# Phase 3 rebuilt as a deeper software pipeline: shared step and iteration helpers, with all five engines' per-iteration order rewritten

A Trainium2 kernel in raw Bass, reviewed for correctness before it was run.

## The reference

~~~python
import numpy as np
import jax
import jax.numpy as jnp
def _softmax(x, axis=-1):
    return jax.nn.softmax(x, axis=axis)
def _gelu(x):
    return jax.nn.gelu(x, approximate=True)
def _silu(x):
    return jax.nn.silu(x)
def _sigmoid(x):
    return jax.nn.sigmoid(x)
def _layernorm(x, axis=-1, eps=1e-05):
    m = jnp.mean(x, axis=axis, keepdims=True)
    v = jnp.var(x, axis=axis, keepdims=True)
    return (x - m) / jnp.sqrt(v + eps)
def _scatter_add(tgt, idx, src, axis=0):
    return tgt.at[idx].add(src)
def _segment_sum(src, seg, n):
    return jax.ops.segment_sum(src, seg, n)
kernel_name = 'mk_seq_postln_d1_jaxref_r4_0ec9a3'
def setup_inputs(seed: int=0):
    np.random.seed(seed)
    _w = jnp.asarray
    def _L0_attn_setup():
        import jax, jax.numpy as jnp
        import numpy as np
        NUM_HEADS = 32
        MAX_BIAS_LENGTH = 256
        ROPE_BASE = 10000.0
        def _rope_cos_sin(seq_len, head_dim, dtype):
            half = head_dim // 2
            inv_freq = 1.0 / ROPE_BASE ** (jnp.arange(0, half, dtype=jnp.float32) / half)
            t = jnp.arange(seq_len, dtype=jnp.float32)
            freqs = jnp.outer(t, inv_freq)
            return (jnp.cos(freqs).astype(dtype), jnp.sin(freqs).astype(dtype))
        def _apply_rope(x, cos, sin):
            half = x.shape[-1] // 2
            x1, x2 = (x[..., :half], x[..., half:])
            c = cos[None, :, None, :]
            s = sin[None, :, None, :]
            return jnp.concatenate([x1 * c - x2 * s, x1 * s + x2 * c], axis=-1)
        key = jax.random.key(seed)
        ks = jax.random.split(key, 7)
        B, S, Dm = (2, 512, 512)
        std = 1.0 / np.sqrt(Dm)
        return {'hidden_states': jax.random.normal(ks[0], (B, S, Dm), jnp.float32), 'Wq': jax.random.normal(ks[1], (Dm, Dm), jnp.float32) * std, 'Wk': jax.random.normal(ks[2], (Dm, Dm), jnp.float32) * std, 'Wv': jax.random.normal(ks[3], (Dm, Dm), jnp.float32) * std, 'Wo': jax.random.normal(ks[4], (Dm, Dm), jnp.float32) * std, 'learnable_bias': jax.random.normal(ks[5], (NUM_HEADS, MAX_BIAS_LENGTH), jnp.float32) * 0.001, 'softmax_offset': jnp.zeros((NUM_HEADS,), jnp.float32)}
    _L0_attn_in = _L0_attn_setup()
    def _L0_ffn_setup():
        import jax, jax.numpy as jnp
        import numpy as np
        BLOCK = 32
        FP4_MAX = 6.0
        FP4_EMAX = 2.0
        def _quant_dequant_mxfp4(x):
            shape = x.shape
            xb = x.reshape(*shape[:-1], shape[-1] // BLOCK, BLOCK)
            amax = jnp.max(jnp.abs(xb), axis=-1, keepdims=True)
            exp = jnp.floor(jnp.log2(jnp.maximum(amax, jnp.finfo(x.dtype).tiny))) - FP4_EMAX
            scale = jnp.where(amax > 0, jnp.exp2(exp), jnp.ones_like(amax))
            q = jnp.clip(xb / scale, -FP4_MAX, FP4_MAX)
            aq = jnp.abs(q)
            lsb = jnp.where(aq < 2.0, 0.5, jnp.where(aq < 4.0, 1.0, 2.0))
            qr = jnp.round(q / lsb) * lsb
            return (qr * scale).reshape(shape)
        key = jax.random.key(seed)
        k1, k2, k3 = jax.random.split(key, 3)
        B, S, K, N = (4, 512, 512, 512)
        inp = jax.random.normal(k1, (B, S, K), dtype=jnp.float32)
        weight = jax.random.normal(k2, (N, K), dtype=jnp.float32) * (1.0 / np.sqrt(K))
        bias = jax.random.normal(k3, (N,), dtype=jnp.float32) * 0.02
        return {'input': inp, 'weight': weight, 'bias': bias}
    _L0_ffn_in = _L0_ffn_setup()
    _d = {'L0_attn_hidden_states': _L0_attn_in['hidden_states'], 'L0_attn_Wq': _L0_attn_in['Wq'], 'L0_attn_Wk': _L0_attn_in['Wk'], 'L0_attn_Wv': _L0_attn_in['Wv'], 'L0_attn_Wo': _L0_attn_in['Wo'], 'L0_attn_learnable_bias': _L0_attn_in['learnable_bias'], 'L0_attn_softmax_offset': _L0_attn_in['softmax_offset'], 'L0_ffn_weight': _L0_ffn_in['weight'], 'L0_ffn_bias': _L0_ffn_in['bias']}
    _x0 = _d['L0_attn_hidden_states']
    _d['L0_attn_hidden_states'] = jax.random.normal(jax.random.fold_in(jax.random.key(seed), 1), (4, 1024, 512), dtype=_x0.dtype)
    del _x0
    return _d
def reference(L0_attn_hidden_states, L0_attn_Wq, L0_attn_Wk, L0_attn_Wv, L0_attn_Wo, L0_attn_learnable_bias, L0_attn_softmax_offset, L0_ffn_weight, L0_ffn_bias):
    def _L0_attn_ref(hidden_states, Wq, Wk, Wv, Wo, learnable_bias, softmax_offset):
        import jax, jax.numpy as jnp
        import numpy as np
        NUM_HEADS = 32
        MAX_BIAS_LENGTH = 256
        ROPE_BASE = 10000.0
        def _rope_cos_sin(seq_len, head_dim, dtype):
            half = head_dim // 2
            inv_freq = 1.0 / ROPE_BASE ** (jnp.arange(0, half, dtype=jnp.float32) / half)
            t = jnp.arange(seq_len, dtype=jnp.float32)
            freqs = jnp.outer(t, inv_freq)
            return (jnp.cos(freqs).astype(dtype), jnp.sin(freqs).astype(dtype))
        def _apply_rope(x, cos, sin):
            half = x.shape[-1] // 2
            x1, x2 = (x[..., :half], x[..., half:])
            c = cos[None, :, None, :]
            s = sin[None, :, None, :]
            return jnp.concatenate([x1 * c - x2 * s, x1 * s + x2 * c], axis=-1)
        B, S, Dm = hidden_states.shape
        H = NUM_HEADS
        D = Dm // H
        scale = D ** (-0.5)
        q = (hidden_states @ Wq.T).reshape(B, S, H, D)
        k = (hidden_states @ Wk.T).reshape(B, S, H, D)
        v = (hidden_states @ Wv.T).reshape(B, S, H, D)
        cos, sin = _rope_cos_sin(S, D, q.dtype)
        q = _apply_rope(q, cos, sin)
        k = _apply_rope(k, cos, sin)
        q = q.transpose(0, 2, 1, 3)
        k = k.transpose(0, 2, 1, 3)
        v = v.transpose(0, 2, 1, 3)
        scores = jnp.einsum('bhid,bhjd->bhij', q, k) * scale
        i = jnp.arange(S)[:, None]
        j = jnp.arange(S)[None, :]
        diag = i - j
        causal = diag >= 0
        in_band = causal & (diag < MAX_BIAS_LENGTH)
        bias = jnp.where(in_band, learnable_bias[:, jnp.clip(diag, 0, MAX_BIAS_LENGTH - 1)], 0.0)
        scores = scores + bias[None]
        scores = jnp.where(causal[None, None], scores, -jnp.inf)
        off = softmax_offset[None, :, None]
        m = jnp.maximum(jnp.max(scores, axis=-1), off)
        p = jnp.exp(scores - m[..., None])
        denom = jnp.sum(p, axis=-1) + jnp.exp(off - m)
        out = jnp.einsum('bhij,bhjd->bhid', p, v) / denom[..., None]
        out = out.transpose(0, 2, 1, 3).reshape(B, S, Dm)
        return out @ Wo.T
    def _L0_ffn_ref(input, weight, bias):
        import jax, jax.numpy as jnp
        import numpy as np
        BLOCK = 32
        FP4_MAX = 6.0
        FP4_EMAX = 2.0
        def _quant_dequant_mxfp4(x):
            shape = x.shape
            xb = x.reshape(*shape[:-1], shape[-1] // BLOCK, BLOCK)
            amax = jnp.max(jnp.abs(xb), axis=-1, keepdims=True)
            exp = jnp.floor(jnp.log2(jnp.maximum(amax, jnp.finfo(x.dtype).tiny))) - FP4_EMAX
            scale = jnp.where(amax > 0, jnp.exp2(exp), jnp.ones_like(amax))
            q = jnp.clip(xb / scale, -FP4_MAX, FP4_MAX)
            aq = jnp.abs(q)
            lsb = jnp.where(aq < 2.0, 0.5, jnp.where(aq < 4.0, 1.0, 2.0))
            qr = jnp.round(q / lsb) * lsb
            return (qr * scale).reshape(shape)
        orig_shape = input.shape
        a = _quant_dequant_mxfp4(input.reshape(-1, orig_shape[-1]))
        w = _quant_dequant_mxfp4(weight)
        out = jnp.einsum('mk,nk->mn', a, w) + bias
        return out.reshape(*orig_shape[:-1], weight.shape[0])
    x = L0_attn_hidden_states
    x = _layernorm(x + _L0_attn_ref(x, L0_attn_Wq, L0_attn_Wk, L0_attn_Wv, L0_attn_Wo, L0_attn_learnable_bias, L0_attn_softmax_offset), axis=-1)
    x = _layernorm(x + _L0_ffn_ref(x, L0_ffn_weight, L0_ffn_bias), axis=-1)
    return x
_drawn_inputs = setup_inputs
def setup_inputs(seed=0):
    import zlib
    import numpy as np
    out = dict(_drawn_inputs(seed))
    spreads = {'L0_attn_softmax_offset': (0.0, 2.0)}
    factors = {'L0_attn_learnable_bias': 175.54, 'L0_ffn_bias': 4.037}
    for name, (base, spread) in spreads.items():
        noise = np.random.default_rng([zlib.crc32(name.encode()), seed]).standard_normal(out[name].shape)
        drawn = base * np.exp(spread * noise) if base else spread * noise
        out[name] = jnp.asarray(drawn.astype(out[name].dtype))
    for name, factor in factors.items():
        out[name] = (out[name] * factor).astype(out[name].dtype)
    return out
~~~

## The kernel before

This version passed the check below.

Parts that the change does not touch are left out, as marked.

~~~python
from contextlib import ExitStack
import numpy as np
import concourse.bass as bass
from concourse import mybir
FP32 = mybir.dt.float32
FP32R = mybir.dt.float32r
BF16 = mybir.dt.bfloat16
I32 = mybir.dt.int32
ALU = mybir.AluOpType
ACT = mybir.ActivationFunctionType
AX = mybir.AxisListType
P = 128
B, S, DM = 4, 1024, 512
H, D = 32, 16
HALF = D // 2
BIAS = 256
HG = 4
G = H // HG
TOK = B * S
NK = DM // P
CH = 512
NCH = S // CH
NB = S // P
BAND = 3 * P
EXT = 512
PARTS = 3
STACK = 6 * D
ROWS = STACK + PARTS
VW = 2 * D
NEG = -1.0e30
LOWEST = -3.0e38
EPS = 1.0e-5
QBLK = 32
TINY = 2.0 ** -124
Q_PART = (0, 0, 0, 1, 1, 2)
K_DMAS = ((0, 3), (3, 2), (5, 1))
TILES = [(c, J) for c in range(NCH) for J in range(4 * (c + 1))]
NT = len(TILES)
NU = 2 * NT
T_OF_CHUNK = (4, NT)
# ... lines 41 to 48 left out
BANDED = [T for T in range(NT) if band_cols(T)[1]]
NBAND = len(BANDED)
# ... lines 51 to 60 left out
MAX_UNITS = max_units()
NMU = len(MAX_UNITS)
NM = HG * NMU
AHEAD = 2
SPREAD = 22
def units_behind(u):
    return range(min(NM, NM * u // SPREAD), min(NM, NM * (u + 1) // SPREAD))
PV_LEFT, EVAC_LEFT, OT_LEFT = 1, 2, 5
EVAC_0, OT_0, MT = 10, 12, 23
MISC = {}
for _b in range(B):
    if _b:
        MISC[(_b - 1, "O1")] = len(MISC)
    MISC[(_b, "O0")] = len(MISC)
    MISC[(_b, "M")] = len(MISC)
    if _b == B - 1:
        MISC[(_b, "O1")] = len(MISC)
NMISC = len(MISC)
def misc_before(g, b, kind, last):
    skipped = sum(last and (bb, "M") in MISC and MISC[(bb, "M")] < MISC[(b, kind)]
                  for bb in range(B - AHEAD, B))
    return g * NMISC + AHEAD + MISC[(b, kind)] - skipped
def ahead(g, b, k=AHEAD):
    return (g, b + k) if b + k < B else (g + 1, b + k - B)
def ring(base, k, depth):
    return base + max(k - depth + 1, 0)
FIRST = 1
W3 = 2
N3 = TOK // P // W3
def build(nc, hT, h, wqT, wkT, wvT, woT, bias, bias_rev, offset, wff, bff, cos, sin, out):
    ctx = ExitStack()
    with ctx:
        def sb(name, shape, dt=FP32):
            return ctx.enter_context(nc.sbuf_tensor(name, shape, dt))
        def sem(name):
            return ctx.enter_context(nc.semaphore(name))
        def dram(name, shape, dt):
            return nc.dram_tensor(name, shape, dt).ap()
        q_parts = dram("q_parts", [PARTS, D, H, TOK], BF16)
        k_parts = dram("k_parts", [PARTS, D, H, TOK], BF16)
        v_dram = dram("v_dram", [TOK, H * VW], FP32)
        ext_dram = dram("ext_dram", [H, EXT], FP32)
        extk_dram = dram("extk_dram", [H, EXT], FP32)
        extr_dram = dram("extr_dram", [2, H, EXT], FP32)
        toep_q = dram("toep_q", [H, P, BAND], FP32)
        toep_k = dram("toep_k", [H, P, BAND], FP32)
        toep_r = dram("toep_r", [2, H, P, BAND], FP32)
        attn = sb("attn", [P, TOK // P, DM])
# ... lines 109 to 116 left out
        junk = sb("junk", [P, 2, BAND], BF16)
        work = sb("work", [P, 4, CH])
        ident = sb("ident", [P, P])
        ident16 = sb("ident16", [P, P], BF16)
# ... lines 121 to 132 left out
        rden = sb("rden", [P, 2, 4, HG])
        ext_q = work[0:H, 0, :]
        ext_k = work[0:H, 1, :]
        ext_rest = work[0:H, 2:4, :]
        w_sb = attn[:, 0:12, :].rearrange("p (w k) n -> p w k n", w=3)
        hT_sb = attn[:, 12:20, :].rearrange("p (c k) t -> p c k t", c=2)
# ... lines 139 to 151 left out
        ps = ctx.enter_context(nc.psum_tensor("ps", [P, 8, CH], FP32))
# ... lines 153 to 158 left out
        def wide(i, half):
            return st3[i][:, half * W3 * DM:(half + 1) * W3 * DM].rearrange("p (w n) -> p w n", w=W3)
        wo_sb = st3[0].rearrange("p (k n) -> p k n", k=NK)
        wff_sb = st3[1].rearrange("p (k n) -> p k n", k=NK)
        h_in = [wide(2, 0), wide(2, 1)]
        at_in = [wide(3, 0), wide(3, 1)]
        at_T = [wide(4, 0), wide(4, 1)]
        yv = [wide(5, 0), wide(5, 1)]
        x2 = [wide(6, 0), wide(6, 1)]
        x2b = [wide(7, 0), wide(7, 1)]
        res = [probs[:, 0, 0:2, :], probs[:, 0, 2:4, :]]
        qs = [probs[:, 1, 0:2, :], probs[:, 1, 2:4, :]]
        rounded = probs[:, 2, 0:2, :]
# ... lines 172 to 182 left out
        NQ = DM // QBLK
# ... lines 184 to 275 left out
        block = ctx.enter_context(nc.Block())
        def start_counters(eng, counters):
            for counter in counters:
                eng.sem_inc(counter, FIRST)
        def loop_and_peel(eng, n, body):
            with eng.Fori(0, n - 1) as i:
                body(i, False)
            body(n - 1, True)
        @block.sync
        def _(sp):
# ... lines 286 to 309 left out
            sp.wait_ge(ext_stored, 48)
            def skew(vectors, at):
                return bass.AP(tensor=vectors.tensor, offset=at + P - 1, ap=[[EXT, H], [-1, P], [1, BAND]])
            sp.dma_start(toep_q, skew(ext_dram, 0)).then_inc(toep_stored, 16)
# ... lines 314 to 316 left out
            def phase1(b, last):
                for c in range(NCH):
                    for q in range(4):
                        pair = 4 * c + q
                        dst = (q_parts, k_parts)[q // 2]
                        wait_then_address(rot_lo, b * 8 + pair + 1)
                        for s in range(PARTS):
                            for a in range(2):
# ... lines 325 to 329 left out
                    for t in range(4):
                        wait_then_address(v_ready, FIRST + b * 8 + c * 4 + t + 1)
                        sp.dma_start(
                            v_dram[bass.ds(b * S + c * CH + t * P, P), :].rearrange("p (h w) -> p h w", w=VW),
                            v_out[:, t % 2]).then_inc(v_stored[t % 2], 16)
                    if not last:
                        wait_then_address(proj_done, b * 24 + c * 12 + 12)
                        load_hT(b + 1, c)
            loop_and_peel(sp, B, phase1)
            for i in range(2):
                sp.wait_ge(parts_stored[i], FIRST + 16 * 6 * 16)
                sp.wait_ge(v_stored[i], FIRST + 16 * 16)
            sp.wait_ge(toep_stored, 16 * 4)
            def load_stack(g, b, buf):
                def rows(scr, s0, ns):
                    return scr[s0:s0 + ns, :, bass.ds(g * HG, HG), b * S:(b + 1) * S]\
                        .rearrange("s d h t -> (s d) h t")
                for r, s in enumerate(Q_PART):
# ... lines 348 to 352 left out
            def load_v(g, b, buf):
                sp.dma_start(v_sb[:, buf, :, :],
                             v_dram[b * S:(b + 1) * S, bass.ds(g * HG * VW, HG * VW)]
                             .rearrange("(j p) w -> p j w", p=P)).then_inc(v_loaded[buf], 16)
            def load_bias_q(g, hl):
                sp.dma_start(bias_q[:, hl, :],
                             toep_q[bass.ds(g * HG + hl, 1), :, :].rearrange("a p c -> (a p) c"))\
                    .then_inc(bias_q_loaded[hl], 16)
            def load_bias_k(g, par):
                for s in range(2):
                    sp.dma_start(bias_r[:, bass.ds(par, 1), s, :, :].rearrange("p a h c -> p (a h) c").bitcast(FP32),
                                 toep_r[s, bass.ds(g * HG, 2), :, :].rearrange("h p c -> p h c"))\
                        .then_inc(bias_r_loaded, 16)
                sp.dma_start(bias_k[:, bass.ds(par, 1), :, :].rearrange("p a h c -> p (a h) c"),
                             toep_k[bass.ds(g * HG + 2, 2), :, :].rearrange("h p c -> p h c"))\
                    .then_inc(bias_k_loaded, 16)
            def load_shift(n, buf):
# ... lines 370 to 384 left out
            def phase2(g, last):
                for b in range(B):
                    n = g * B + b
                    more = not (last and b >= B - AHEAD)
                    wait_then_address(scored, FIRST + n * NU)
                    if not (last and b >= 1):
                        gs, bs = ahead(g, b, 3)
                        load_stack(gs, bs, bs)
                    if b == 1 and not last:
                        load_bias_k(g + 1, (g + 1) % 2)
                    if not (last and b == B - 1):
                        wait_then_address(pv_done, FIRST + n * NT)
                        gv, bv = ahead(g, b, 1)
                        load_v(gv, bv, bv % 2)
                    if b == 1 and not last:
                        for hl in range(HG):
                            wait_then_address(max_read, (n + 2) * NM + (hl + 1) * NMU)
                            load_bias_q(g + 1, hl)
                    if more:
                        load_shift(n + 2, (b + 2) % B)
            loop_and_peel(sp, G, phase2)
            sp.wait_ge(scored, FIRST + 32 * NU)
            sp.wait_ge(pv_done, FIRST + 32 * NT)
            sp.dma_start(wo_sb, woT.rearrange("(k p) n -> p k n", p=P)).then_inc(wo_loaded, 16)
            sp.dma_start(wff_sb, wff.rearrange("(k p) n -> p k n", p=P)).then_inc(wff_loaded, 16)
            sp.dma_start(bff_sb, bff.partition_broadcast(P)).then_inc(bff_loaded, 16)
            def load_h(s, par):
                sp.dma_start(h_in[par],
                             h[bass.ds(s * W3 * P, W3 * P), :].rearrange("(w p) n -> p w n", p=P))\
                    .then_inc(h_loaded[par], 16)
            load_h(0, 0)
            load_h(1, 1)
            def phase3(s2, last):
                for par in range(2):
                    s = s2 * 2 + par
                    if not last:
                        wait_then_address(y_read, FIRST + s + 1)
                        load_h(s + 2, par)
                    wait_then_address(out_ready, FIRST + 2 * s + 2)
                    sp.dma_start(out[bass.ds(s * W3 * P, W3 * P), :].rearrange("(w p) n -> p w n", p=P),
                                 res[par]).then_inc(out_stored[par], 16)
            loop_and_peel(sp, N3 // 2, phase3)
            for i in range(2):
                sp.wait_ge(out_stored[i], FIRST + 16 * N3 // 2)
        @block.tensor
        def _(pe):
            start_counters(pe, [scored, pv_done])
            def wait_bank(b, k):
                if k < 0:
                    pe.wait_ge(raw_ready, FIRST + b * 8)
                    pe.wait_ge(v_ready, FIRST + b * 8)
                elif k % 12 < 8:
                    pe.wait_ge(raw_ready, FIRST + b * 8 + k // 12 * 4 + k % 12 // 2 + 1)
                else:
                    pe.wait_ge(v_ready, FIRST + b * 8 + k // 12 * 4 + k % 12 - 8 + 1)
            def phase1(b, last):
                for c in range(NCH):
                    pe.wait_ge(hT_loaded[c], (b + 1) * 16)
                    for i in range(12):
                        k = c * 12 + i
# ... lines 445 to 457 left out
                        mm.then_inc(proj_done, 1)
            loop_and_peel(pe, B, phase1)
            wait_bank(B, -1)
            pe.wait_ge(ident_ready, 5)
            pe.wait_ge(ones_set, 4)
            def maxima(g, b, n, ks, first=False):
                for k in ks:
                    I, c0, c1 = MAX_UNITS[k % NMU]
                    hl = k // NMU
                    if k == 0:
                        pe.wait_ge(stack_loaded[b], 16 * 9 * (g + 1))
                    if not first or n * NM + k >= 2:
                        pe.wait_ge(max_read, n * NM + k - 1)
                    pe.matmul(ps_max[:, k % 2, 0:c1 - c0], q_stack[0:STACK, b, hl, I * P:(I + 1) * P],
                              k_stack[0:STACK, b, hl, c0:c1], start=True, stop=True).then_inc(max_scored, 1)
            def scores(g, b, n, u):
# ... lines 474 to 478 left out
                b0, bw = band_cols(u // 2)
                on_pe = bw and u % 2 == 0
                for hh in range(2):
                    hl = 2 * (u % 2) + hh
                    mm = pe.matmul(ps_s[:, u % 2, hh, 0:w], k_stack[0:ROWS, b, hl, J * P:(J + 1) * P],
                                   q_stack[0:ROWS, b, hl, i0:i0 + w], start=True, stop=not on_pe)
                    if on_pe:
                        for s in range(2):
                            rhs = bias_r[:, bass.ds(g % 2, 1), s, hh, b0:b0 + bw].rearrange("p a c -> p (a c)")
                            mm = pe.matmul(ps_s[:, 0, hh, 0:bw], ident_r[:, :], rhs,
                                           start=False, stop=(s == 1))
# ... lines 490 to 508 left out
            def transpose_shift(n, before):
                pe.wait_ge(shift_steps, 4 * n + 2)
                if not isinstance(before, int) or before > 0:
                    pe.wait_ge(misc_read, before)
                pe.transpose(ps_t[0:HG * NB, 0:P], shift[:, :], ident[:, :]).then_inc(transposed, 1)
# ... lines 514 to 516 left out
            def phase2(g, last):
                for b in range(B):
                    n = g * B + b
                    ga, ba = ahead(g, b)
                    more = not (last and b >= B - AHEAD)
                    for u in range(NU):
                        scores(g, b, n, u)
                        if b and u == PV_LEFT:
                            pv(g, b - 1, n - 1, NT - 1)
                        if u % 2 and u > 1:
                            pv(g, b, n, u // 2 - 1)
                        if more:
                            maxima(ga, ba, n + 2, units_behind(u))
                        if b and u == OT_LEFT:
                            transpose_out(g, b - 1, n - 1, 1, last)
                        if u == OT_0:
                            transpose_out(g, b, n, 0, last)
                        if u == MT and more:
                            transpose_shift(n + 2, misc_before(g, b, "M", last))
                    if b == B - 1:
                        pv(g, b, n, NT - 1)
                        transpose_out(g, b, n, 1, last)
            loop_and_peel(pe, G, phase2)
            pe.wait_ge(exp_done, FIRST + 32 * NU)
            pe.wait_ge(misc_read, G * NMISC)
# ... lines 542 to 551 left out
            def transpose_attn(s, par):
                pe.wait_ge(at_copied, s + 1)
                pe.wait_ge(at_evac, FIRST + s)
                for w in range(W3):
                    for kt in range(NK):
                        mm = pe.transpose(ps_at[:, w, kt * P:(kt + 1) * P],
                                          at_in[par][:, w, kt * P:(kt + 1) * P], ident[:, :])
                mm.then_inc(at_t, 1)
            def out_projection(s, par):
                pe.wait_ge(at_evac, FIRST + s + 1)
                pe.wait_ge(y_read, FIRST + s)
                for w in range(W3):
                    for kt in range(NK):
                        mm = pe.matmul(ps_y[:, w, :], at_T[par][:, w, kt * P:(kt + 1) * P], wo_sb[:, kt, :],
                                       start=(kt == 0), stop=(kt == NK - 1))
                mm.then_inc(y_done, 1)
            def transpose_quantised(s, par):
                pe.wait_ge(a_ready, FIRST + s + 1)
                pe.wait_ge(a_evac, FIRST + s)
                for w in range(W3):
                    for kt in range(NK):
                        mm = pe.transpose(ps_a[:, w, kt * P:(kt + 1) * P], aq[par][:, w, kt * P:(kt + 1) * P],
                                          ident16[:, :])
                mm.then_inc(a_t, 1)
            def linear(s, par):
                pe.wait_ge(a_evac, FIRST + s + 1)
                pe.wait_ge(z_read, FIRST + s)
                for w in range(W3):
                    for kt in range(NK):
                        mm = pe.matmul(ps_z[:, w, :], aq_T[par][:, w, kt * P:(kt + 1) * P], wq_T[:, kt, :],
                                       start=(kt == 0), stop=(kt == NK - 1))
                mm.then_inc(z_done, 1)
            for s in range(2):
                transpose_attn(s, s)
                out_projection(s, s)
            def phase3(s2, last):
                for par in range(2):
                    s = s2 * 2 + par
                    transpose_quantised(s, par)
                    if not last:
                        transpose_attn(s + 2, par)
                    linear(s, par)
                    if not last:
                        out_projection(s + 2, par)
            loop_and_peel(pe, N3 // 2, phase3)
        @block.scalar
        def _(act):
            start_counters(act, [raw_ready, v_ready, exp_done, o_copied, at_evac, a_evac, out_ready])
            def phase1(b, last):
                for c in range(NCH):
                    for q in range(4):
                        pair = 4 * c + q
                        k = c * 12 + 2 * q
                        act.wait_ge(proj_done, b * 24 + k + 2)
                        act.wait_ge(raw_read_dve, FIRST + ring(b * 8, pair, 2))
                        act.wait_ge(sin_ready, FIRST + ring(b * 8, pair, 2))
                        act.activation(raw[:, q % 2, :, :], ps[:, k % 8:k % 8 + 2, :], ACT.Copy,
                                       scale=float(D) ** -0.5 if q < 2 else 1.0).then_inc(raw_ready, 1)
                        act.wait_ge(rot_ready, FIRST + b * 8 * 2 + 2 * pair + 2)
                        act.wait_ge(parts_stored[q % 2], FIRST + b * 4 * 96 + (pair // 2) * 96)
                        act.activation(part_bufs[q % 2][:, 0, :, :], rot[:, q % 2, :, :], ACT.Copy)\
                            .then_inc(rot_hi, 1)
                        act.wait_ge(rest_ready, b * 8 + pair + 1)
                        act.activation(part_bufs[q % 2][:, 1, :, :], rest, ACT.Copy).then_inc(rot_mid, 1)
                    for t in range(4):
# ... lines 617 to 623 left out
            act.wait_ge(ones_set, 3)
            loop_and_peel(act, B, phase1)
            act.wait_ge(rot_lo, 32)
            def exp_unit(g, b, n, u):
                c, J, i0, w = tile_cols(u // 2)
                if u % 2 and u // 2 in BANDED:
                    act.wait_ge(biased, n * NBAND + BANDED.index(u // 2) + 1)
                else:
# ... lines 632 to 644 left out
            def phase2(g, last):
                for b in range(B):
                    n = g * B + b
                    for u in range(NU):
                        exp_unit(g, b, n, u)
                        if b and u == EVAC_LEFT:
                            copy_out(n - 1, 1, NT)
                        if u == EVAC_0:
                            copy_out(n, 0, T_OF_CHUNK[0])
                    if not (last and b >= B - AHEAD):
                        exp_off(n + 2, (b + 2) % B)
                    if b == B - 1:
                        copy_out(n, 1, NT)
            loop_and_peel(act, G, phase2)
            for kt in range(NK):
                act.wait_ge(wq_t, kt + 1)
                act.activation(wq_T[:, kt, :], ps_w[:, 0:DM], ACT.Copy).then_inc(wq_copied, 1)
            def copy_attn_T(s, par):
                act.wait_ge(at_t, s + 1)
                act.activation(at_T[par], ps_at, ACT.Copy).then_inc(at_evac, 1)
            def copy_quantised_T(s, par):
                act.wait_ge(a_t, s + 1)
                act.activation(aq_T[par], ps_a, ACT.Copy).then_inc(a_evac, 1)
            def root(which, s, par, stats_done, done):
                act.wait_ge(stats_done, s * 6 + 4)
                act.activation(std[:, which, par, :], mv[:, which, par, :, 1], ACT.Sqrt,
                               bias=eps[:, :]).then_inc(done, 1)
            def normalise(which, s, par, stats_done, dst, src, done):
                act.wait_ge(stats_done, s * 6 + 6)
                for w in range(W3):
                    act.activation(dst[:, w, :], src[:, w, :], ACT.Identity,
                                   bias=nmr[:, which, par, w:w + 1], scale=rstd[:, which, par, w:w + 1])\
                        .then_inc(done, 1)
            def stage1_end(s, par):
                root(0, s, par, ln1_steps, std1)
                normalise(0, s, par, ln1_steps, x2[par], yv[par], x2_ready)
            for s in range(2):
                copy_attn_T(s, s)
                stage1_end(s, s)
            def phase3(s2, last):
                for par in range(2):
                    s = s2 * 2 + par
                    copy_quantised_T(s, par)
                    if not last:
                        copy_attn_T(s + 2, par)
                    root(1, s, par, ln2_steps, std2)
                    act.wait_ge(out_stored[par], FIRST + s2 * 16)
                    normalise(1, s, par, ln2_steps, res[par], zv, out_ready)
                    if not last:
                        stage1_end(s + 2, par)
            loop_and_peel(act, N3 // 2, phase3)
        @block.gpsimd
        def _(pool):
            start_counters(pool, [sin_ready, a_ready])
            pool.memset(ext_q[:, 0:P], 0.0).then_inc(ext_zeroed, 1)
            pool.memset(ext_q[:, P + BIAS:EXT], NEG).then_inc(ext_zeroed, 1)
            pool.memset(ext_k[:, 0:P - 1], NEG).then_inc(ext_zeroed, 1)
            pool.memset(ext_k[:, P - 1 + BIAS:EXT], 0.0).then_inc(ext_zeroed, 1)
            pool.memset(ident[:, :], 0.0).then_inc(ident_set, 1)
            pool.wait_ge(ident_set, 1)
            pool.affine_select(out=ident[:, :], in_=ident[:, :], compare_op=ALU.not_equal, fill=1.0,
                               base=0, pattern=[[-1, P]], channel_multiplier=1).then_inc(ident_ready, 1)
            pool.wait_ge(ident_ready, 1)
            pool.tensor_copy(ident16[:, :], ident[:, :]).then_inc(ident_ready, 1)
            pool.wait_ge(ident_ready, 2)
            pool.memset(k_stack[STACK:ROWS, 0:3, :, :], 1.0).then_inc(ones_set, 1)
            pool.wait_ge(ones_set, 1)
            for r in range(2):
                pool.memset(v_out[:, r, :, D:VW], 1.0).then_inc(ones_set, 1)
# ... lines 714 to 724 left out
            def phase1(b, last):
                for c in range(NCH):
                    for q in range(4):
                        pair = 4 * c + q
                        pool.wait_ge(raw_ready, FIRST + b * 8 + pair + 1)
                        pool.wait_ge(rot_ready, FIRST + b * 16 + 2 * max(pair - 1, 0))
                        pool.tensor_tensor(by_sin[:, q % 2, :, :], raw[:, q % 2, :, :],
                                           rope_cs[:, 1, q % 2, c:c + 1, :].broadcast_to([P, 2, CH]),
                                           ALU.mult).then_inc(sin_ready, 1)
            loop_and_peel(pool, B, phase1)
            pool.wait_ge(rot_lo, 32)
            for i in range(2):
# ... lines 737 to 742 left out
            pool.wait_ge(pv_done, FIRST + 32 * NT)
            def copy_attn(s, par):
                pool.tensor_copy(at_in[par], attn[:, bass.ds(s * W3, W3), :]).then_inc(at_copied, 1)
            def scale_q(s, par):
                pool.wait_ge(x2_ready, 2 * (s + 1))
                pool.wait_ge(q_steps, s * 5 + 5)
                pool.tensor_tensor(qs[par].rearrange("p w (q e) -> p (w q) e", e=QBLK),
                                   x2[par].rearrange("p w (q e) -> p (w q) e", e=QBLK),
                                   qinv[:, par * 2 * NQ:(par + 1) * 2 * NQ].unsqueeze(2)
                                   .broadcast_to([P, 2 * NQ, QBLK]), ALU.mult).then_inc(q_scaled, 1)
                pool.tensor_tensor(x2b[par], x2[par], bff_sb.unsqueeze(1).broadcast_to([P, W3, DM]),
                                   ALU.add).then_inc(x2b_ready, 1)
            def unscale_q(s, par):
                pool.wait_ge(round_steps, s * 5 + 5)
                pool.tensor_tensor(aq[par].rearrange("p w (q e) -> p (w q) e", e=QBLK),
                                   rounded.rearrange("p w (q e) -> p (w q) e", e=QBLK),
                                   qscale[:, par * 2 * NQ:(par + 1) * 2 * NQ].unsqueeze(2)
                                   .broadcast_to([P, 2 * NQ, QBLK]), ALU.mult).then_inc(a_ready, 1)
            pool.wait_ge(bff_loaded, 16)
            copy_attn(0, 0)
            copy_attn(1, 1)
            scale_q(0, 0)
            unscale_q(0, 0)
            def phase3(s2, last):
                for par in range(2):
                    s = s2 * 2 + par
                    if not last:
                        pool.wait_ge(at_t, s + 1)
                        copy_attn(s + 2, par)
                    if not (last and par):
                        scale_q(s + 1, 1 - par)
                        unscale_q(s + 1, 1 - par)
            loop_and_peel(pool, N3 // 2, phase3)
        @block.vector
        def _(dve):
            start_counters(dve, [raw_read_dve, rot_ready, y_read, z_read])
            dve.wait_ge(rope_loaded, 32)
            def phase1(b, last):
                for c in range(NCH):
                    for q in range(4):
                        pair = 4 * c + q
                        dve.wait_ge(raw_ready, FIRST + b * 8 + pair + 1)
                        dve.tensor_tensor(by_cos, raw[:, q % 2, :, :],
                                          rope_cs[:, 0, q % 2, c:c + 1, :].broadcast_to([P, 2, CH]),
                                          ALU.mult).then_inc(raw_read_dve, 1)
                        dve.wait_ge(raw_read_dve, FIRST + b * 8 + pair + 1)
                        dve.wait_ge(sin_ready, FIRST + b * 8 + pair + 1)
                        dve.tensor_tensor(rot[:, q % 2, 0, :], by_cos[:, 0, :], by_sin[:, q % 2, 1, :],
                                          ALU.subtract).then_inc(rot_ready, 1)
                        dve.tensor_tensor(rot[:, q % 2, 1, :], by_cos[:, 1, :], by_sin[:, q % 2, 0, :],
                                          ALU.add).then_inc(rot_ready, 1)
                        dve.wait_ge(rot_ready, FIRST + b * 16 + 2 * pair + 2)
                        dve.wait_ge(rot_hi, b * 8 + pair + 1)
                        dve.tensor_tensor(rest, rot[:, q % 2, :, :], part_bufs[q % 2][:, 0, :, :],
                                          ALU.subtract).then_inc(rest_ready, 1)
                        dve.wait_ge(rot_mid, b * 8 + pair + 1)
                        dve.tensor_tensor(part_bufs[q % 2][:, 2, :, :], rest, part_bufs[q % 2][:, 1, :, :],
                                          ALU.subtract).then_inc(rot_lo, 1)
                        dve.wait_ge(rot_lo, b * 8 + pair + 1)
            loop_and_peel(dve, B, phase1)
            dve.wait_ge(off_loaded, 16)
            dve.tensor_scalar(neg_off[:, :], off[:, :], -1.0, None, ALU.mult).then_inc(neg_off_ready, 1)
# ... lines 805 to 832 left out
            def add_bias(g, n, T):
# ... lines 834 to 837 left out
                tile = ps_s[:, 1, :, 0:bw]
                dve.tensor_tensor(tile, tile, bias_k[:, bass.ds(g % 2, 1), :, b0:b0 + bw]
                                  .rearrange("p a h c -> p (a h) c"), ALU.add).then_inc(biased, 1)
            def shifts(g, n, par, before):
# ... lines 842 to 847 left out
                def heads(t):
                    return t[:, bass.ds(g * HG, HG)].unsqueeze(2).broadcast_to([P, HG, NB])
                dve.tensor_tensor(by_head(shift[:, :]), by_head(neg_max[:, :]), heads(neg_off),
                                  ALU.min).then_inc(shift_steps, 1)
# ... lines 852 to 862 left out
                dve.tensor_tensor(shift_parts[:, 2, :], shift_rest[:, :], shift_parts[:, 1, :],
                                  ALU.subtract).then_inc(shift_split, 1)
            def normalise(g, b, n, c, last):
                before = misc_before(g, b, f"O{c}", last)
                f = n * 2 + c
# ... lines 868 to 908 left out
            MASK = 0x7F800000
            ROUND = 1.5 * 2.0 ** 22
            def by_block(t):
                return t.rearrange("p w (q e) -> p (w q) e", e=QBLK)
            def per_block(t, par):
                return t[:, par * W3 * NQ:(par + 1) * W3 * NQ]
            def spread(t, par):
                return per_block(t, par).unsqueeze(2).broadcast_to([P, W3 * NQ, QBLK])
            def scales(x, par, steps, base):
                dve.tensor_reduce(per_block(amax, par), by_block(x), AX.X, ALU.max,
# ... lines 919 to 956 left out
            def moments(which, x, par, steps, s):
                for w in range(W3):
                    dve.bn_stats(stats[:, which, w, :], x[:, w, :]).then_inc(steps, 1)
                dve.wait_ge(steps, s * 6 + 2)
                dve.sem_inc(dve_passed, 1)
                for w in range(W3):
                    dve.bn_aggr(mv[:, which, par, w, :], stats[:, which, w, :]).then_inc(steps, 1)
            def factors(which, par, steps, std_ready, s):
                dve.wait_ge(std_ready, s + 1)
                dve.reciprocal(rstd[:, which, par, :], std[:, which, par, :]).then_inc(steps, 1)
                dve.wait_ge(steps, s * 6 + 5)
                dve.scalar_tensor_tensor(nmr[:, which, par, :], mv[:, which, par, :, 0], -1.0,
                                         rstd[:, which, par, :], ALU.mult, ALU.mult).then_inc(steps, 1)
            def residual1(s, par, half):
                dve.wait_ge(y_done, s + 1)
                dve.wait_ge(h_loaded[par], 16 * (half + 1))
                dve.tensor_tensor(yv[par], ps_y, h_in[par], ALU.add).then_inc(y_read, 1)
                dve.wait_ge(y_read, FIRST + s + 1)
                moments(0, yv[par], par, ln1_steps, s)
            def residual2(s, par):
                dve.wait_ge(z_done, s + 1)
                dve.wait_ge(x2b_ready, s + 1)
                dve.wait_ge(out_ready, FIRST + 2 * s)
                dve.tensor_tensor(zv, ps_z, x2b[par], ALU.add).then_inc(z_read, 1)
                dve.wait_ge(z_read, FIRST + s + 1)
                moments(1, zv, par, ln2_steps, s)
            def block_scales(s, par):
                dve.wait_ge(x2_ready, 2 * (s + 1))
                scales(x2[par], par, q_steps, s * 5)
            def round_scaled(s, par):
                dve.wait_ge(q_scaled, s + 1)
                dve.wait_ge(a_ready, FIRST + s)
                round_fp4(qs[par], round_steps, s * 5)
            for s in range(2):
                residual1(s, s, 0)
                factors(0, s, ln1_steps, std1, s)
            block_scales(0, 0)
            round_scaled(0, 0)
            def phase3(s2, last):
                for par in range(2):
                    s = s2 * 2 + par
                    if not (last and par):
                        block_scales(s + 1, 1 - par)
                    residual2(s, par)
                    if not last:
                        residual1(s + 2, par, s2 + 1)
                    factors(1, par, ln2_steps, std2, s)
                    if not last:
                        factors(0, par, ln1_steps, std1, s + 2)
                    if not (last and par):
                        round_scaled(s + 1, 1 - par)
            loop_and_peel(dve, N3 // 2, phase3)
def rope_tables():
    inv = np.float32(1.0) / np.float32(10000.0) ** (np.arange(HALF, dtype=np.float32) / np.float32(HALF))
    ang = (np.arange(S, dtype=np.float32)[None, :] * inv[:, None].astype(np.float32)).astype(np.float32)
    out = []
    for f in (np.cos, np.sin):
        t = f(ang).astype(np.float32)
        t = np.repeat(t, H, axis=0).reshape(2, P, S).transpose(1, 0, 2)
        out.append(np.ascontiguousarray(t))
    return out
def kernel(**inputs):
    import concourse.bacc as bacc
    from concourse.bass_utils import run_bass_kernel_spmd
    x = {k.removeprefix("L0_"): np.asarray(v) for k, v in inputs.items()}
    def by_dim(w):
        return w.reshape(H, D, DM).transpose(2, 1, 0).reshape(DM, DM)
    hs = x["attn_hidden_states"].reshape(TOK, DM)
    cos, sin = rope_tables()
    arrays = {
# ... lines 1027 to 1034 left out
    args = {k: nc.dram_tensor(k, list(v.shape), FP32, kind="ExternalInput").ap() for k, v in arrays.items()}
    out = nc.dram_tensor("out", [TOK, DM], FP32, kind="ExternalOutput").ap()
# ... lines 1037 to 1040 left out
~~~

## The change

The last phase (output projection, first layernorm, MXFP4 quantise, linear, second layernorm) runs 16 steps of two token tiles each. The change replaces the hand-written prologue, two-step loop and peeled tail on every engine with one helper, `iterations3`. It runs iterations from -4 to 15 and asks `at(j)` for the step that lies j ahead. Each engine then works on several steps per iteration, with the attention side up to four or five steps ahead of the final layernorm, so that no engine waits long on another. Buffers stay double or single, and the existing semaphores carry the order.

~~~diff
--- before.py
+++ after.py
@@ -86,8 +86,21 @@
     return base + max(k - depth + 1, 0)
 FIRST = 1
 W3 = 2
 N3 = TOK // P // W3
+LEAD = 4
+class Step3:
+    def __init__(self, pair, k):
+        self.s, self.par, self.turn = 2 * pair + k, k % 2, pair + k // 2
+        self.exists = not isinstance(self.s, int) or 0 <= self.s < N3
+def iterations3(eng, body):
+    for i in range(-LEAD, 0):
+        body(lambda j: Step3(0, i + j))
+    with eng.Fori(0, (N3 - LEAD) // 2 - 1) as pair:
+        for k in range(2):
+            body(lambda j: Step3(pair, k + j))
+    for i in range(N3 - LEAD - 2, N3):
+        body(lambda j: Step3(0, i + j))
 def build(nc, hT, h, wqT, wkT, wvT, woT, bias, bias_rev, offset, wff, bff, cos, sin, out):
     ctx = ExitStack()
     with ctx:
         def sb(name, shape, dt=FP32):
@@ -407,24 +420,24 @@
             sp.wait_ge(pv_done, FIRST + 32 * NT)
             sp.dma_start(wo_sb, woT.rearrange("(k p) n -> p k n", p=P)).then_inc(wo_loaded, 16)
             sp.dma_start(wff_sb, wff.rearrange("(k p) n -> p k n", p=P)).then_inc(wff_loaded, 16)
             sp.dma_start(bff_sb, bff.partition_broadcast(P)).then_inc(bff_loaded, 16)
-            def load_h(s, par):
-                sp.dma_start(h_in[par],
-                             h[bass.ds(s * W3 * P, W3 * P), :].rearrange("(w p) n -> p w n", p=P))\
-                    .then_inc(h_loaded[par], 16)
-            load_h(0, 0)
-            load_h(1, 1)
-            def phase3(s2, last):
-                for par in range(2):
-                    s = s2 * 2 + par
-                    if not last:
-                        wait_then_address(y_read, FIRST + s + 1)
-                        load_h(s + 2, par)
-                    wait_then_address(out_ready, FIRST + 2 * s + 2)
-                    sp.dma_start(out[bass.ds(s * W3 * P, W3 * P), :].rearrange("(w p) n -> p w n", p=P),
-                                 res[par]).then_inc(out_stored[par], 16)
-            loop_and_peel(sp, N3 // 2, phase3)
+            def load_h(t):
+                sp.dma_start(h_in[t.par],
+                             h[bass.ds(t.s * W3 * P, W3 * P), :].rearrange("(w p) n -> p w n", p=P))\
+                    .then_inc(h_loaded[t.par], 16)
+            load_h(Step3(0, 0))
+            load_h(Step3(0, 1))
+            def iteration(at):
+                if at(3).exists and at(5).exists:
+                    wait_then_address(y_read, FIRST + at(3).s + 1)
+                    load_h(at(5))
+                t = at(0)
+                if t.exists:
+                    wait_then_address(out_ready, FIRST + W3 * t.s + W3)
+                    sp.dma_start(out[bass.ds(t.s * W3 * P, W3 * P), :].rearrange("(w p) n -> p w n", p=P),
+                                 res[t.par]).then_inc(out_stored[t.par], 16)
+            iterations3(sp, iteration)
             for i in range(2):
                 sp.wait_ge(out_stored[i], FIRST + 16 * N3 // 2)
         @block.tensor
         def _(pe):
@@ -580,21 +593,14 @@
                     for kt in range(NK):
                         mm = pe.matmul(ps_z[:, w, :], aq_T[par][:, w, kt * P:(kt + 1) * P], wq_T[:, kt, :],
                                        start=(kt == 0), stop=(kt == NK - 1))
                 mm.then_inc(z_done, 1)
-            for s in range(2):
-                transpose_attn(s, s)
-                out_projection(s, s)
-            def phase3(s2, last):
-                for par in range(2):
-                    s = s2 * 2 + par
-                    transpose_quantised(s, par)
-                    if not last:
-                        transpose_attn(s + 2, par)
-                    linear(s, par)
-                    if not last:
-                        out_projection(s + 2, par)
-            loop_and_peel(pe, N3 // 2, phase3)
+            def iteration(at):
+                for work, t in ((transpose_attn, at(4)), (transpose_quantised, at(1)),
+                                (out_projection, at(4)), (linear, at(1))):
+                    if t.exists:
+                        work(t.s, t.par)
+            iterations3(pe, iteration)
         @block.scalar
         def _(act):
             start_counters(act, [raw_ready, v_ready, exp_done, o_copied, at_evac, a_evac, out_ready])
             def phase1(b, last):
@@ -674,26 +680,28 @@
                 for w in range(W3):
                     act.activation(dst[:, w, :], src[:, w, :], ACT.Identity,
                                    bias=nmr[:, which, par, w:w + 1], scale=rstd[:, which, par, w:w + 1])\
                         .then_inc(done, 1)
-            def stage1_end(s, par):
-                root(0, s, par, ln1_steps, std1)
+            def normalise1(s, par):
                 normalise(0, s, par, ln1_steps, x2[par], yv[par], x2_ready)
-            for s in range(2):
-                copy_attn_T(s, s)
-                stage1_end(s, s)
-            def phase3(s2, last):
-                for par in range(2):
-                    s = s2 * 2 + par
-                    copy_quantised_T(s, par)
-                    if not last:
-                        copy_attn_T(s + 2, par)
-                    root(1, s, par, ln2_steps, std2)
-                    act.wait_ge(out_stored[par], FIRST + s2 * 16)
-                    normalise(1, s, par, ln2_steps, res[par], zv, out_ready)
-                    if not last:
-                        stage1_end(s + 2, par)
-            loop_and_peel(act, N3 // 2, phase3)
+            def normalise2(s, par, turn):
+                act.wait_ge(out_stored[par], FIRST + turn * 16)
+                normalise(1, s, par, ln2_steps, res[par], zv, out_ready)
+            def iteration(at):
+                t = at(3)
+                if t.exists:
+                    root(0, t.s, t.par, ln1_steps, std1)
+                if at(4).exists:
+                    copy_attn_T(at(4).s, at(4).par)
+                if t.exists:
+                    normalise1(t.s, t.par)
+                if at(1).exists:
+                    copy_quantised_T(at(1).s, at(1).par)
+                t = at(0)
+                if t.exists:
+                    root(1, t.s, t.par, ln2_steps, std2)
+                    normalise2(t.s, t.par, t.turn)
+            iterations3(act, iteration)
         @block.gpsimd
         def _(pool):
             start_counters(pool, [sin_ready, a_ready])
             pool.memset(ext_q[:, 0:P], 0.0).then_inc(ext_zeroed, 1)
@@ -759,21 +767,21 @@
                                    qscale[:, par * 2 * NQ:(par + 1) * 2 * NQ].unsqueeze(2)
                                    .broadcast_to([P, 2 * NQ, QBLK]), ALU.mult).then_inc(a_ready, 1)
             pool.wait_ge(bff_loaded, 16)
             copy_attn(0, 0)
-            copy_attn(1, 1)
-            scale_q(0, 0)
-            unscale_q(0, 0)
-            def phase3(s2, last):
-                for par in range(2):
-                    s = s2 * 2 + par
-                    if not last:
-                        pool.wait_ge(at_t, s + 1)
-                        copy_attn(s + 2, par)
-                    if not (last and par):
-                        scale_q(s + 1, 1 - par)
-                        unscale_q(s + 1, 1 - par)
-            loop_and_peel(pool, N3 // 2, phase3)
+            def iteration(at):
+                t = at(1)
+                if t.exists:
+                    unscale_q(t.s, t.par)
+                t = at(5)
+                if t.exists:
+                    if not isinstance(t.s, int) or t.s > 1:
+                        pool.wait_ge(at_t, t.s - 1)
+                    copy_attn(t.s, t.par)
+                t = at(2)
+                if t.exists:
+                    scale_q(t.s, t.par)
+            iterations3(pool, iteration)
         @block.vector
         def _(dve):
             start_counters(dve, [raw_read_dve, rot_ready, y_read, z_read])
             dve.wait_ge(rope_loaded, 32)
@@ -986,27 +994,23 @@
             def round_scaled(s, par):
                 dve.wait_ge(q_scaled, s + 1)
                 dve.wait_ge(a_ready, FIRST + s)
                 round_fp4(qs[par], round_steps, s * 5)
-            for s in range(2):
-                residual1(s, s, 0)
-                factors(0, s, ln1_steps, std1, s)
-            block_scales(0, 0)
-            round_scaled(0, 0)
-            def phase3(s2, last):
-                for par in range(2):
-                    s = s2 * 2 + par
-                    if not (last and par):
-                        block_scales(s + 1, 1 - par)
-                    residual2(s, par)
-                    if not last:
-                        residual1(s + 2, par, s2 + 1)
-                    factors(1, par, ln2_steps, std2, s)
-                    if not last:
-                        factors(0, par, ln1_steps, std1, s + 2)
-                    if not (last and par):
-                        round_scaled(s + 1, 1 - par)
-            loop_and_peel(dve, N3 // 2, phase3)
+            def iteration(at):
+                t = at(3)
+                if t.exists:
+                    residual1(t.s, t.par, t.turn)
+                if at(1).exists:
+                    round_scaled(at(1).s, at(1).par)
+                if t.exists:
+                    factors(0, t.par, ln1_steps, std1, t.s)
+                if at(0).exists:
+                    residual2(at(0).s, at(0).par)
+                if at(2).exists:
+                    block_scales(at(2).s, at(2).par)
+                if at(0).exists:
+                    factors(1, at(0).par, ln2_steps, std2, at(0).s)
+            iterations3(dve, iteration)
 def rope_tables():
     inv = np.float32(1.0) / np.float32(10000.0) ** (np.arange(HALF, dtype=np.float32) / np.float32(HALF))
     ang = (np.arange(S, dtype=np.float32)[None, :] * inv[:, None].astype(np.float32)).astype(np.float32)
     out = []
~~~

## The check

The check is the build for the chip, then a run in the instruction-level simulator with its race detector on. The run must end, and the outputs must be finite and agree with the reference within bounds. The ways it can end:

A. it passes
B. a data race: two accesses to the same memory (SBUF, PSUM or DRAM) that nothing orders, a PSUM bank conflict among them
C. a semaphore race: a wait that different increments can meet, or an increment or clear that is not ordered with a wait and can change what the wait sees
D. deadlock or hang: instructions wait on each other for ever, whether the build finds the cycle, the simulator stops, or the run times out
E. NaN or inf turns up in an output or on the way
F. wrong values: finite, but they differ from the reference by more than the check allows
G. a read of memory that was never written or still holds another tile's data, or an access out of bounds
H. the build refuses the kernel: no space, an operand or instruction that the hardware rules do not allow, or a check of the builder such as low-precision accumulation
I. the chip stops the program with an error

## The review, before the run

**Trip counts.** `N3` is 16 and `LEAD` is 4. The prologue covers i = -4..-1, the loop has 5 trips of two (i = 0..9), and the tail covers 10..15. Inside the loop the largest step is 9+5 = 14, so an unconditional `exists` is right. `turn` equals s//2 for odd and even k. `h_loaded` waits for 16*(s//2+1). `out_stored` waits for FIRST+16*(s//2). The final wait is 1+128, which is 8 stores per parity. All agree.

**Deadlock.** Iteration i was traced on every engine.
- DVE `residual1(i+3)` needs PE's `out_projection(i+3)` from i-1.
- `factors(0, i+3)` needs ACT's `root(0, i+3)`, the first ACT work of iteration i.
- `linear(i+1)` needs `residual2(i)`, which needs `linear(i)` from i-1.
- `factors(1, i)` needs `root(1, i)`, behind `copy_quantised_T(i+1)`. That goes back through PE and `unscale_q(i+1)` to `round_scaled(i+1)`, which is earlier on DVE.

No cycle was found, and the prologue and tail also close.

**Buffers found ordered.**
- `at_in`: `at_t >= s-1` covers the transpose of s-2.
- `ps_at`, `ps_y`, `ps_a`, `ps_z`: guarded by `at_evac`, `y_read`, `a_evac`, `z_read`.
- `at_T`, `aq_T`: the transpose of s follows the matmul of s-2 in PE order.
- `h_in`: the load of s+2 waits for `y_read` of s.
- `yv`, `rstd[0]`, `nmr[0]`: `block_scales(i+1)` in i-1 waited for `x2_ready`, so `normalise1(i+1)` is done.
- `stats`, `mv`, `std`: `factors` sits between consecutive `moments`, and `root` waits on step counts.
- `zv`, `res`: guarded by `out_ready` and `out_stored`.
- `x2b`: `scale_q(i+2)` waits for `q_steps` from `block_scales(i+2)`, which follows `residual2(i)`.
- `qs`, `rounded`, `qscale`, `qinv`: covered by `round_steps`, `a_ready`, `q_scaled`.
- `aq`: `residual2(i-1)` waited for `z_done` before `round_scaled(i+1)`.

**Least trusted: `x2[par]`, two buffers.** ACT's `normalise1(i+3)` overwrites the buffer of step i+1. Three reads of step i+1 must be finished: `block_scales` on DVE and both instructions of `scale_q` on Pool. The first Pool instruction forms `qs` and raises `q_scaled`. The second, `pool.tensor_tensor(x2b[par], x2[par], ...)`, also reads `x2` and raises only `x2b_ready`.

Before the overwrite ACT waits for `ln1_steps >= 6*(i+3)+6`, raised by `factors(0, i+3)`. Ahead of that, DVE has run `round_scaled(i+1)`, which waits for `q_scaled >= i+2`. This covers the `qs` read and, through `q_steps`, the DVE read. It does not cover the `x2b` read, which comes after `qs` on Pool.

The other routes were followed as well:
- `x2b_ready >= i+2` is waited for only in `residual2(i+1)`, in DVE iteration i+1.
- `copy_attn_T(i+4)` leads back to `copy_attn(i+4)`, which Pool issues before `scale_q(i+1)`.
- `unscale_q(i+1)` does follow the read, but it reaches ACT through `copy_quantised_T(i+1)`, which ACT runs after `normalise1(i+3)`.

The first case is i = -1: Pool's `x2b` read of step 0 against ACT's write of step 2. The only DVE wait on that Pool work so far is `q_scaled >= 1`.

The old order closed this. `stage1_end(s+2)` came after `normalise(1, s)`, which depended on `residual2(s)` and its `x2b_ready >= s+1`. It also came after `copy_quantised_T(s)`.

In time, the rounding on DVE probably outlasts the Pool add, so the values may well come out right. Nothing orders the accesses, however, and a detector working on ordering would report them.

**Numerics, shapes, build.** The arithmetic is unchanged. Register expressions such as `t.s - 1` have precedents in the old code. Each compute counter touched here is raised by one engine. Each DMA semaphore here has one transfer in flight.

Chances: A 19, B 71, C 3, D 3, E 0, F 1, G 1, H 2, I 0.

Forecast: B.

## The result

The version failed with a data race.

~~~text
RaceCondition: Single-core race (core 0)
WRITE(k_stack) without proper synchronization with prior op READ(k_stack) which is Pool instruction #60, but this WRITE is only synchronized with Pool instructions through #59.
Prior Instruction I-6314 :  PL TensorTensor out=[dt.float32@k_stack_set+6144:[[8192, 128], [1, 1024]]] in=[dt.float32@k_stack_set+4096:[[8192, 128], [1, 1024]], dt.float32@bias_q_set:[[1536, 128], [0, 2], [1, 512]]] op=AluOpType.add  update:S[x2b_ready]++1
Current Instruction I-6028 : ACT Activation wait:S[ln1_steps]>=18 out=[dt.float32@k_stack_set+4096:[[8192, 128], [1, 512]]] in=[dt.float32@k_stack_set+2048:[[8192, 128], [1, 512]], dt.float32@nmr_set:[[8, 128], [1, 1]], dt.float32@rstd_set:[[8, 128], [1, 1]], 0] func=ActivationFunctionType.Identity  update:S[x2_ready]++1
~~~

## The repair

A later version passed the same check. Against the failing version:

~~~diff
--- before.py
+++ after.py
@@ -676,18 +676,20 @@
                 act.activation(std[:, which, par, :], mv[:, which, par, :, 1], ACT.Sqrt,
                                bias=eps[:, :]).then_inc(done, 1)
             def normalise(which, s, par, stats_done, dst, src, done):
                 act.wait_ge(stats_done, s * 6 + 6)
                 for w in range(W3):
                     act.activation(dst[:, w, :], src[:, w, :], ACT.Identity,
                                    bias=nmr[:, which, par, w:w + 1], scale=rstd[:, which, par, w:w + 1])\
                         .then_inc(done, 1)
             def normalise1(s, par):
+                if not isinstance(s, int) or s > 1:
+                    act.wait_ge(x2b_ready, s - 1)
                 normalise(0, s, par, ln1_steps, x2[par], yv[par], x2_ready)
             def normalise2(s, par, turn):
                 act.wait_ge(out_stored[par], FIRST + turn * 16)
                 normalise(1, s, par, ln2_steps, res[par], zv, out_ready)
             def iteration(at):
                 t = at(3)
                 if t.exists:
                     root(0, t.s, t.par, ln1_steps, std1)
                 if at(4).exists:
~~~

## Why

The fault is a reused buffer with two readers on Pool, of which the new order waits for only one.

`scale_q` reads `x2[par]` twice. The first instruction forms `qs[par]` and raises `q_scaled`. The second is `pool.tensor_tensor(x2b[par], x2[par], ...)` and raises only `x2b_ready`. There are two `x2` buffers, so ACT's normalise of step s overwrites the buffer that step s-2 used.

The tool's message fits this exactly.
- The ACT instruction waits for `S[ln1_steps]>=18`. `normalise` waits for `s * 6 + 6`, so s = 2 and `par` is 0.
- It reads `k_stack_set+2048` and writes `k_stack_set+4096`, 512 wide: one of the two `W3` pieces of `x2[0]`.
- The Pool instruction reads 1024 elements from the same +4096, adds a row broadcast over two tiles, writes +6144 and updates `x2b_ready`. It is the second instruction of `scale_q` for buffer 0, and before step 2 is normalised that means step 0.

The order of events in iteration terms is as follows. Pool runs `scale_q(0)` in iteration -2, where `at(2)` is step 0. In iteration -1, DVE runs `residual1` of step 2, then `round_scaled` of step 0, then `factors` of step 2, which brings `ln1_steps` to 3 × 6 = 18. ACT then runs `normalise1` of step 2.

On that path the only proof about `scale_q(0)` is `dve.wait_ge(q_scaled, s + 1)` in `round_scaled`, which proves the first instruction finished. The tool says the write is ordered with Pool only through #59 and the read is #60. That agrees with the two instructions standing next to each other in the code.

The one consumer of `x2b_ready` in the failing version is `residual2`. For step 0 it runs in iteration 0, after the overwrite. In general, at `normalise1(i+3)` the newest `residual2` that ACT has behind it is step i-1, from `normalise2(i-1)`. That gives `x2b_ready >= i`, while i+2 is needed.

Before the change, `stage1_end(s + 2, par)` came after `normalise(1, s, ...)` on ACT. That waited on `factors(1, ...)`, which follows `residual2(s)` and its `dve.wait_ge(x2b_ready, s + 1)`. The deeper pipeline moved the overwrite ahead of that chain and put nothing in its place.

The repair adds `act.wait_ge(x2b_ready, s - 1)` at the head of `normalise1`. `x2b_ready` is not among the counters started at `FIRST`, and it rises once per step, so s-1 means steps 0 to s-2 have been added. For s = 2 it waits for 1, the instruction named in the message. Steps 0 and 1 have no earlier user in this phase, hence the guard `s > 1`; in the register-indexed loop s is at least 3.

This cures the fault: the writer now waits on the reader's own completion. It adds no cycle, since `scale_q(i+1)` is issued an iteration earlier and depends only on work issued earlier than `normalise1(i+3)`, the DMA loads included. The repair is that wait alone, and the version with it passed. So nothing else in `iterations3`, `Step3` or the other engines' order needed changing to pass this check.

The evidence does not show whether the simulated values were wrong, or whether later steps would have been reported too. By the count above, later steps lacked the same order (not run).

## On a chip

Nothing in the program would hold ACT back until the Pool add is done on a chip: "Trainium Architecture — The Big Picture" in the Trainium skill says the engines run in parallel, meet only through semaphores, and that unsynchronised access to shared memory is a real hazard. If ACT overtook the Pool add, `x2b` of one step would take values of the step two later and the output would be finite but wrong. Whether the timing ever lets that happen is not shown; the rounding work on DVE in between may usually hide it.

## The review in hindsight

The forecast was right, and so was the place: the review named the instruction, the semaphore and the first case, "Pool's `x2b` read of step 0 against ACT's write of step 2". The tool reported that pair.

The deciding step was to list the reads of `x2[par]` by instruction rather than by function. `scale_q` looks like one reader, yet its two instructions raise different semaphores, and the review asked which of them the overwrite is ordered behind. It then followed three other routes, `copy_attn_T`, `unscale_q` and `residual2`, and found each one too early or too late.

Comparing with the old order confirmed it, since that order had ACT behind `residual2(s)` before overwriting. The guess that the rounding "probably outlasts the Pool add" was kept apart from the question of order, as it should be.

## What to carry to other kernels

When a pipeline is deepened or its stages reordered, list for every reused buffer each instruction that reads it, and find a wait by the next writer that proves that very instruction finished. A helper that issues two instructions with two semaphores counts as two readers, and a wait on the first says nothing about the second. Look also at what the old order guaranteed without a wait of its own, because a reordering can drop such guarantees silently.
